# A change to a kernel

A Trainium2 kernel in raw Bass. Each change is traced through the code before it is run; then its result is given, and at the end why.

## The inputs

From the reference program:

~~~python
kernel_name = 'mk_gnn_resnorm_d2_gnn_r8_608ab7'
~~~

The reference program's inputs, by name, type and shape:

~~~text
x: float32 [1250, 512]
src: int32 [21250]
dst: int32 [21250]
edge_attr_128: float32 [21250, 128]
edge_attr_4: float32 [21250, 4]
edge_attr_8: float32 [21250, 8]
L0_gnn_W_up0: float32 [128, 128]
L0_gnn_W_up1: float32 [128, 128]
L0_gnn_W_mlp1: float32 [8, 64]
L0_gnn_W_mlp2: float32 [64, 64]
L0_gnn_W_mlp3: float32 [64, 64]
L0_gnn_W_mlp4: float32 [64, 512]
L0_gnn_W_out0: float32 [256, 128]
L0_gnn_W_out1: float32 [256, 128]
L1_gnn_We: float32 [3, 128, 512]
L1_gnn_be: float32 [3, 512]
L1_gnn_eps: float32 [3]
L1_gnn_W1: float32 [3, 512, 512]
L1_gnn_b1: float32 [3, 512]
L1_gnn_W2: float32 [3, 512, 512]
L1_gnn_b2: float32 [3, 512]
L1_gnn_gamma: float32 [3, 512]
L1_gnn_beta: float32 [3, 512]
L1_gnn_Wf: float32 [512, 512]
L1_gnn_bf: float32 [512]
~~~

## The kernel

This version passes the check below. Parts that the changes do not touch are left out, as marked.

~~~python
from contextlib import ExitStack
import concourse.bass as bass
from concourse import mybir
ALU = mybir.AluOpType
ACT = mybir.ActivationFunctionType
AX_X = mybir.AxisListType.X
F32 = mybir.dt.float32
F32R = mybir.dt.float32r
BF16 = mybir.dt.bfloat16
I32 = mybir.dt.int32
P = 128
QT = 4
RT = 3
QE = QT * P
SILU_2MOM = 1.679177
AVG_NEIGHBORS = 10.0
# ... lines 17 to 23 stand in the diff
    ET = src_t.shape[1]
    NQ = ET // QT
    L = We.shape[0]
    MUL = W_up0.shape[0]
    HID = W_m2.shape[0]
    RB = W_m1.shape[0]
    FC = D // P
    PAIRS = NT // 2
    LAST_ROWS = N - (NT - 1) * P
    assert MUL == P and D == 512 and NT % 2 == 0 and 2 * HID == P and ea_t.shape[0] == P
    table_up = nc.dram_tensor("table_up", (NP, D), F32, kind="Internal").ap()
    table_h = nc.dram_tensor("table_h", (NP, D), F32, kind="Internal").ap()
    ea_parts = nc.dram_tensor("ea_parts", (ET, P, 2 * P), F32, kind="Internal").ap()
    with ExitStack() as ctx:
        def sb(name, shape, dt=F32):
            return ctx.enter_context(nc.sbuf_tensor(name, shape, dt))
        def sem(name):
            return ctx.enter_context(nc.semaphore(name))
        bank = [ctx.enter_context(nc.psum_tensor(f"bank{k}", [P, 512], F32)) for k in range(8)]
        src_idx = sb("src_idx", [P, ET], I32)
# ... lines 44 to 49 left out
        zeros = sb("zeros", [P, 512], BF16)
        minus_half = sb("minus_half", [P, 1])
        ranges = sb("ranges", [1, L * NT * RANGE_WORDS], I32)
        h_now = sb("h_now", [P, NT, D])
        h_first = sb("h_first", [P, NT, D])
        sums = sb("sums", [P, NT, 2 * D])
# ... lines 56 to 66 stand in the diff
        ef_sb = sb("ef_sb", [2 * RB, QE // 2])
        mlp_h = sb("mlp_h", [P, 3, QE // 2])
        x_in = pre[:, 0:2, :]
        x_all = sums[:].rearrange("p a n -> p (a n)")[:, 0:4 * NP].rearrange("p (c n) -> p c n", c=4)
        m_in, m_t = msg[:, 0:2, :], msg[:, 2:4, :]
        g_in = msg[:, 0, :].rearrange("p (b n) -> p b n", b=2)
        g_t = msg[:, 1, :].rearrange("p (b n) -> p b n", b=2)
        z_in = msg[:, 2, :].rearrange("p (b n) -> p b n", b=2)
        z_t = msg[:, 3, :].rearrange("p (b n) -> p b n", b=2)
# ... lines 76 to 80 left out
        ea_raw = pre[:, 3, :]
        ea_split = ea_slot[:].rearrange("p t n -> p (t n)")
# ... lines 83 to 86 left out
        wm4 = sb("wm4", [P, 4 * MUL])
        wo0 = sb("wo0", [P, 2, P])
        wo1 = sb("wo1", [P, 2, P])
        we_raw = sb("we_raw", [P, D])
        we_hi = sb("we_hi", [P, D], F32R)
        we_lo = sb("we_lo", [P, D], F32R)
        w1_sb = sb("w1_sb", [P, FC, D])
        w2_sb = sb("w2_sb", [P, FC, D])
        b1_bc = sb("b1_bc", [P, D])
        b2_bc = sb("b2_bc", [P, D])
        gamma_bc = sb("gamma_bc", [P, D])
        beta_bc = sb("beta_bc", [P, D])
        be_bc = sb("be_bc", [P, D])
# ... lines 100 to 122 left out
        s_er = sem("ea_raw_loaded")
        s_es_hi, s_es_lo = sem("ea_hi_made"), sem("ea_lo_made")
        s_esw = sem("ea_parts_written")
        s_ef = sem("ef_loaded")
        s_mlp, s_silu = sem("mlp_multiplied"), sem("silu_done")
        s_tpw = sem("tpw_multiplied")
        s_g0 = [sem(f"first_gathered{j}") for j in range(QT)]
# ... lines 130 to 135 stand in the diff
                                              sem("mt_saved_dve"), sem("projected"))
        s_ln0, s_rs0, s_h0, s_h0c, s_rows0 = (sem("first_var_made"), sem("first_rstd_made"), sem("first_h_made"),
                                              sem("first_h_copied"), sem("first_rows_ready"))
        s_n0 = sem("first_chain")
        s_tbl = sem("table_rows_written")
        s_we, s_lw = sem("we_loaded"), sem("layer_weights_loaded")
        s_wsp = sem("we_split")
        s_ea = [sem(f"ea_loaded{j}") for j in range(QT)]
        s_g1 = [sem(f"gathered{j}") for j in range(QT)]
        s_idx1 = sem("idx_copied")
# ... lines 146 to 151 stand in the diff
            sem("z_transposed"), sem("zt_saved"), sem("w2_multiplied"))
        s_yb, s_yr, s_var, s_rs, s_n1, s_rows = (sem("y_made"), sem("y_relu"), sem("var_made"), sem("rstd_made"),
                                                 sem("node_chain"), sem("rows_ready"))
        s_wf, s_fi, s_ftr, s_ft, s_fm = (sem("wf_loaded"), sem("f_copied"), sem("f_transposed"), sem("ft_saved"),
                                         sem("wf_multiplied"))
        s_fvar, s_frs, s_fn, s_frows, s_out = (sem("f_var_made"), sem("f_rstd_made"), sem("f_chain"),
                                               sem("out_rows_ready"), sem("out_written"))
        block = ctx.enter_context(nc.Block())
        def node_range(eng, row, words):
            low = [0, 1, -L * NT * NQ, 0]
            high = [L * NT * NQ, L * NT * NQ, NQ, ET]
            return [eng.value_load(ranges[0:1, bass.ds(row * RANGE_WORDS + k, 1)], min_val=low[k], max_val=high[k])
                    for k in range(words)]
        def quad_of(step, off):
            return nc.s_assert_within(step + off, 0, NQ - 1,
                                      skip_runtime_bounds_check_because="the ranges are made of quads 0 .. NQ-1")
        def row_block(buffer, t, left):
            return buffer[:, bass.ds(t, 1), left:left + D].rearrange("p a n -> p (a n)")
        def rows_of(table, t):
            return table[bass.ds(t * P, P), :]
        @block.sync
        def _(sp):
# ... lines 174 to 179 left out
            sp.dma_start(wm4[0:HID, :], W_m4).then_inc(s_w0, 16)
            sp.dma_start(wm4[HID:P, :], W_m4).then_inc(s_w0, 16)
            sp.dma_start(wo0[:], W_out0.rearrange("(c p) n -> p c n", p=P)).then_inc(s_w0, 16)
# ... lines 183 to 188 stand in the diff
                sp.dma_start(wm2[g * HID:(g + 1) * HID, g * HID:(g + 1) * HID], W_m2).then_inc(s_wb, 16)
                sp.dma_start(wm3[g * HID:(g + 1) * HID, g * HID:(g + 1) * HID], W_m3).then_inc(s_wb, 16)
            sp.wait_ge(s_rng, 1)
            with sp.Fori(0, PAIRS) as i:
                for b in range(2):
                    start, end, off = node_range(sp, i * 2 + b, 3)
                    with sp.Fori(start, end) as step:
                        sp.wait_ge(s_mlp, step * 3 + 1)
                        sp.nop(nofuse=True)
                        sp.dma_start(ef_sb[:], ef_t[:, bass.ds(quad_of(step, off) * (QE // 2), QE // 2)]).then_inc(s_ef, 16)
                        sp.wait_ge(s_es_lo, step + 1)
                        sp.nop(nofuse=True)
                        sp.dma_start(ea_raw[:], ea_t[:, bass.ds(quad_of(step, off) * QE, QE)]).then_inc(s_er, 16)
            last_end = sp.value_load(ranges[0:1, (NT - 1) * RANGE_WORDS + 1:(NT - 1) * RANGE_WORDS + 2],
                                     min_val=1, max_val=L * NT * NQ)
# ... lines 204 to 206 left out
            with sp.Fori(0, PAIRS) as i:
                for b in range(2):
                    t = i * 2 + b
                    sp.wait_ge(s_h0, t + 1)
                    sp.nop(nofuse=True)
                    sp.dma_start(x_in[:, b, :], rows_of(x, t)).then_inc(s_x[b], 16)
                for b in range(2):
                    t = i * 2 + b
                    sp.wait_ge(s_rows0, t + 1)
                    sp.nop(nofuse=True)
                    sp.dma_start(rows_of(table_h, t), sums[:, bass.ds(t, 1), 0:D].rearrange("p a n -> p (a n)")).then_inc(s_tbl, 16)
# ... lines 218 to 239 stand in the diff
                    sp.dma_start(rows_of(table_h, t), sums[:, bass.ds(t, 1), D:2 * D].rearrange("p a n -> p (a n)")).then_inc(s_tbl, 16)
            sp.dma_start(w1_sb[:], Wf.rearrange("(c p) n -> p c n", p=P)).then_inc(s_wf, 16)
            sp.dma_start(b1_bc[:], bf.partition_broadcast(P)).then_inc(s_wf, 16)
            with sp.Fori(0, NT - 1) as t:
                sp.wait_ge(s_frows, t + 3)
                sp.nop(nofuse=True)
                sp.dma_start(rows_of(out, t), sums[:, bass.ds(t, 1), 0:D].rearrange("p a n -> p (a n)")).then_inc(s_out, 16)
            sp.wait_ge(s_frows, NT + 2)
# ... lines 248 to 250 left out
            sp.wait_ge(s_tbl, 16 * NT * (L + 1))
        @block.gpsimd
        def _(pool):
            nc.gpsimd.iota(iota_int, [[1, NP]], base=0, channel_multiplier=0).then_inc(s_iota, 1)
            nc.gpsimd.iota(q_int, [[0, NT], [1, NQ]], base=1, channel_multiplier=0).then_inc(s_iota, 1)
            nc.gpsimd.memset(ones[:], 1.0).then_inc(s_const, 1)
            nc.gpsimd.memset(zeros[:], 0.0).then_inc(s_const, 1)
            nc.gpsimd.memset(minus_half[:], -0.5).then_inc(s_const, 1)
# ... lines 259 to 275 stand in the diff
            with pool.Fori(0, PAIRS) as i:
# ... lines 277 to 284 stand in the diff
                    nc.gpsimd.tensor_tensor(rstd[:, b:b + 1], var_eps[:, b:b + 1], minus_half[:], ALU.pow).then_inc(s_rs0, 1)
            with pool.Fori(0, L) as l:
                pool.wait_ge(s_tbl, (l + 1) * (16 * NT))
                pool.nop(nofuse=True)
                with pool.Fori(0, PAIRS) as i:
# ... lines 290 to 297 stand in the diff
                        nc.gpsimd.tensor_tensor(rstd[:, b:b + 1], var_eps[:, b:b + 1], minus_half[:], ALU.pow).then_inc(s_rs, 1)
            with pool.Fori(0, PAIRS) as i:
                for b in range(2):
                    pool.wait_ge(s_fvar, i * 2 + b + 3)
                    nc.gpsimd.tensor_tensor(rstd[:, b:b + 1], var_eps[:, b:b + 1], minus_half[:], ALU.pow).then_inc(s_frs, 1)
        @block.tensor
        def _(pe):
            def up_project(t):
                if t >= 4:
                    pe.wait_ge(s_up_ev, t - 3)
                for c in range(4):
                    last = nc.tensor.matmul(bank[4 + t % 4][:, c * P:(c + 1) * P], x_all[:, c, t * P:(t + 1) * P],
# ... lines 310 to 317 left out
            for k in range(4):
                w = NT * ET // 4
                nc.tensor.matmul(bank[k][0:1, 0:w], ones[:, 0:1], ind_flat[:, k * w:(k + 1) * w],
# ... lines 321 to 325 left out
            def mlp(layer, at):
                if layer == 0:
                    pe.wait_ge(s_ef, at * 16 + 16)
                pe.wait_ge(s_silu, at * 3 + 3 + layer)
# ... lines 330 to 370 stand in the diff
                for c in range(8):
                    last = nc.tensor.transpose(bank[2 * b + c // 4][:, (c % 4) * P:(c % 4 + 1) * P],
                                               m_in[:, b, c * P:(c + 1) * P], ident[:])
                last.then_inc(s_mtr, 1)
            def project(t, b):
                pe.wait_ge(s_mt_a, t + 1)
                pe.wait_ge(s_mt_d, t + 1)
                pe.wait_ge(s_h0, t + 1)
# ... lines 379 to 381 left out
                for o, c, w, half in pairs:
                    last = nc.tensor.matmul(bank[4 + b][:, o * P:(o + 1) * P], m_t[:, b, c * P:(c + 1) * P],
                                            w[:, half, :], start=(half == 0), stop=(half == 1))
                last.then_inc(s_prj, 1)
            pe.wait_ge(s_acc0, NT + 2)
            for b in range(2):
                transpose_sums(b, b)
            with pe.Fori(0, PAIRS - 1) as i:
                for b in range(2):
                    project(i * 2 + b, b)
# ... lines 392 to 406 stand in the diff
                    last = nc.tensor.transpose(bank[dst_bank][:, c * P:(c + 1) * P], source[:, c * P:(c + 1) * P], ident[:])
                last.then_inc(done, 1)
            def dense(dst_bank, source_t, w, done):
                for c in range(FC):
                    last = nc.tensor.matmul(bank[dst_bank][:, :], source_t[:, c * P:(c + 1) * P], w[:, c, :],
                                            start=(c == 0), stop=(c == FC - 1))
                last.then_inc(done, 1)
# ... lines 414 to 438 stand in the diff
                    pe.wait_ge(s_gi, n + 1)
                    transposes(b, g_in[:, b, :], s_gtr)
                def times_w1(n, b):
                    pe.wait_ge(s_gt, n + 1)
                    dense(2 + b, g_t[:, b, :], w1_sb, s_z1)
                def transpose_z(n, b):
                    pe.wait_ge(s_zi, n + 1)
                    transposes(4 + b, z_in[:, b, :], s_ztr)
                def times_w2(n, b):
                    pe.wait_ge(s_zt, n + 1)
                    pe.wait_ge(s_yb, n + 1)
# ... lines 450 to 483 left out
        def _(act):
# ... lines 485 to 496 left out
            def silu(layer, at):
                act.wait_ge(s_mlp, at * 3 + 4 + layer)
                if layer == 2:
                    act.wait_ge(s_tpw, at * QT + QT)
                scale = float(RB) ** -0.5 if layer == 0 else SILU_2MOM * float(HID) ** -0.5
                nc.scalar.activation(mlp_h[:, layer, :], bank[2 + layer % 2][:, 0:QE // 2], ACT.Silu,
                                     scale=scale).then_inc(s_silu, 1)
            for layer in range(3):
                silu(layer, 0)
            with act.Fori(0, PAIRS) as i:
                for b in range(2):
# ... lines 508 to 525 stand in the diff
                                                     .rearrange("p a c -> p (a c)"))
# ... lines 527 to 533 stand in the diff
                    last.then_inc(s_acc0, 1)
            def copy_sums(t, b):
                act.wait_ge(s_mtr, t + 1)
                nc.scalar.copy(m_in[:, b, 0:D], sums[:, bass.ds(t, 1), 0:D].rearrange("p a n -> p (a n)")).then_inc(s_mi_a, 1)
            def save_sums_t(t, b):
                act.wait_ge(s_mtr, t + 3)
                act.wait_ge(s_prj, t + 1)
                nc.scalar.copy(m_t[:, b, 0:D], bank[2 * b][:, :]).then_inc(s_mt_a, 1)
            def keep_first(t, b):
                act.wait_ge(s_h0, t + 3)
                nc.scalar.copy(h_first[:, bass.ds(t, 1), :], h_now[:, bass.ds(t, 1), :]).then_inc(s_h0c, 1)
            act.wait_ge(s_acc0, NT + 2)
# ... lines 546 to 552 left out
                    copy_sums(t + 2, b)
                    keep_first(t, b)
            save_sums_t(NT - 1, 1)
# ... lines 556 to 561 stand in the diff
                        start, end = node_range(act, t, 2)
# ... lines 563 to 574 stand in the diff
                    act.wait_ge(s_gtr, n + 3)
                    act.wait_ge(s_z1, n + 1)
                    nc.scalar.copy(g_t[:, b, :], bank[b][:, :]).then_inc(s_gt, 1)
                def save_z_t(n, b):
                    act.wait_ge(s_ztr, n + 3)
                    act.wait_ge(s_z2, n + 1)
                    nc.scalar.activation(z_t[:, b, :], bank[4 + b][:, :], ACT.Relu).then_inc(s_zt, 1)
                def relu_y(n, b):
                    act.wait_ge(s_yb, n + 3)
# ... lines 584 to 613 left out
        def _(dve):
# ... lines 615 to 617 left out
                ins.then_inc(s_d, 1)
                dve.wait_ge(s_d, chain[0])
# ... lines 620 to 628 stand in the diff
            link(V.tensor_copy(q_up, q_int))
            dve.wait_ge(s_dst, 16)
# ... lines 631 to 686 left out
            link(V.tensor_scalar(y_attr[:], y_attr[:], SILU_2MOM * float(HID) ** -0.5, None, ALU.mult))
            dve.wait_ge(s_w0, 16 * 6)
            link(V.tensor_scalar(wo0[:, 1, :], wo0[:, 1, :], 3.0 ** -0.5, None, ALU.mult))
            link(V.tensor_scalar(eps_bc[:], eps_bc[:], 1.0, None, ALU.add))
            def one_hot(target, column, t, done):
                V.tensor_scalar(target, node_iota[:, bass.ds(t * P, P)], dst_f[:, bass.ds(column, 1)], None,
                                ALU.is_equal).then_inc(done, 1)
            dve.wait_ge(s_rng, 1)
            with dve.Fori(0, PAIRS) as i:
                for b in range(2):
                    t = i * 2 + b
# ... lines 698 to 711 stand in the diff
                            s = [gat[:, j, k * P:(k + 1) * P] for k in range(4)]
                            w = [bank[j % 2][:, k * P:(k + 1) * P] for k in range(4)]
                            dot_j = dot[:, j, :]
                            dve.wait_ge(s_g0[j], step * 16 + 16)
                            V.tensor_scalar(dot_j, s[1], y[1], None, ALU.mult).then_inc(s_dot, 1)
                            dve.wait_ge(s_tpw, tile + 1 + QT)
                            dve.wait_ge(s_p2, tile + 1)
# ... lines 719 to 735 stand in the diff
                dve.nop(nofuse=True)
                V.bn_aggr(mean_var[:, b, :], stats[:, b, :]).then_inc(counter, 1)
                dve.wait_ge(counter, base + 2)
                V.tensor_scalar(var_eps[:, b:b + 1], mean_var[:, b, 1:2], LN_EPS, None, ALU.add).then_inc(var_done, 1)
            def copy_sums(t, b):
                dve.wait_ge(s_mtr, t + 1)
                V.tensor_copy(m_in[:, b, D:2 * D], sums[:, bass.ds(t, 1), D:2 * D].rearrange("p a n -> p (a n)")).then_inc(s_mi_d, 1)
            def save_sums_t(t, b):
                dve.wait_ge(s_mtr, t + 3)
                dve.wait_ge(s_prj, t + 1)
                V.tensor_copy(m_t[:, b, D:2 * D], bank[2 * b + 1][:, :]).then_inc(s_mt_d, 1)
            def finish_first(t, b):
# ... lines 748 to 764 left out
                V.tensor_tensor(sums[:, bass.ds(t, 1), 0:D].rearrange("p a n -> p (a n)"), now, be_bc[:],
                                ALU.add).then_inc(s_rows0, 1)
            dve.wait_ge(s_acc0, NT + 2)
# ... lines 768 to 774 left out
                    copy_sums(t + 2, b)
                    finish_first(t, b)
# ... lines 777 to 797 stand in the diff
                                V.scalar_tensor_tensor(e_parts[:, j, 1, :], pre[:, j, :], 0.0,
                                                       e_parts[:, j, 0, :].bitcast(F32), ALU.max,
# ... lines 800 to 815 stand in the diff
                    V.scalar_tensor_tensor(g_in[:, b, :], row_block(h_now, t, 0), eps_bc[:, bass.ds(l, 1)],
                                           row_block(sums, t, 0), ALU.mult, ALU.add).then_inc(s_gi, 1)
                def make_z(t, b):
                    n = l * NT + t
                    dve.wait_ge(s_z1, n + 3)
                    dve.wait_ge(s_ztr, n + 1)
                    V.tensor_tensor(z_in[:, b, :], bank[2 + b][:, :], b1_bc[:], ALU.add).then_inc(s_zi, 1)
                def finish(t, b):
                    n = l * NT + t
                    y = y_buf[:, b, :]
                    dve.wait_ge(s_z2, n + 3)
                    V.tensor_tensor(y, bank[6 + b][:, :], b2_bc[:], ALU.add).then_inc(s_yb, 1)
                    dve.wait_ge(s_yr, n + 1)
                    row_stats(b, y, s_n1, n * 4, s_var)
                    V.scalar_tensor_tensor(y, y, mean_var[:, b, 0:1], gamma_bc[:], ALU.subtract, ALU.mult).then_inc(s_n1, 1)
                    dve.wait_ge(s_n1, n * 4 + 3)
                    dve.wait_ge(s_rs, n + 1)
                    V.scalar_tensor_tensor(row_block(h_now, t, 0), y, rstd[:, b:b + 1], beta_bc[:],
# ... lines 834 to 840 stand in the diff
                make_z(0, 0)
                with dve.Fori(0, PAIRS - 1) as i:
# ... lines 843 to 866 left out
def kernel(x, src, dst, edge_attr_128, edge_attr_4, edge_attr_8, L0_gnn_W_up0, L0_gnn_W_up1, L0_gnn_W_mlp1,
# ... lines 868 to 880 left out
    xp = np.pad(x, ((0, node_pad), (0, 0)))
    planes = np.stack([xp[:, :mul].T] + [xp[:, mul + m::3].T for m in range(3)])
    efp = np.pad(ef, ((0, pad), (0, 0))).reshape(quads, 2, QE // 2, ef.shape[1])
    arrays = {
        "x": xp,
        "x_planes": planes,
        "src_t": np.pad(src, (0, pad)).reshape(-1, P).T,
        "dst_t": np.pad(dst, (0, pad + QE), constant_values=-1).reshape(-1, P).T,
        "ea_t": np.pad(ea, ((0, pad), (0, 0))).T,
        "ya": np.pad(y4, ((0, pad), (0, 0))).reshape(-1, P, 4).transpose(1, 0, 2).reshape(P, -1),
# ... lines 891 to 897 stand in the diff
    arrays = {f"in_{k}": np.ascontiguousarray(v) for k, v in arrays.items()}
    nc = bacc.Bacc("TRN2", target_bir_lowering=False, num_devices=1)
# ... lines 900 to 904 left out
~~~

## The check

Each version is built for the chip and then run in the instruction-level simulator with its race detector on. The run must end, and the outputs must be finite and agree with the reference within bounds. A version can fail by a data race, a semaphore race, a deadlock, NaN or inf, wrong values, a read of memory that it has not written, or a refusal by the build. The simulator fills memory that was never written with NaN and refuses most reads of bytes that still belong to an earlier tile.

## Change 1, to the kernel above

~~~diff
--- before.py
+++ after.py
@@ -17,7 +17,7 @@
 LN_EPS = 1e-5
 RANGE_WORDS = 4
 def build(nc, x, x_planes, src_t, dst_t, ea_t, ya, ef_t, W_up0, W_up1, W_m1, W_m2, W_m3, W_m4, W_out0, W_out1,
-          We, be, be_next, eps, W1, b1, W2, b2, gamma, beta, Wf, bf, out):
+          We, We_next, be, be_next, eps, W1, b1, W2, b2, gamma, beta, Wf, bf, out):
     N, D = out.shape
     NT = x.shape[0] // P
     NP = NT * P
@@ -56,11 +56,11 @@
         idx = sb("idx", [P, QT], I32)
         gat = sb("gat", [P, QT, D])
         pre = sb("pre", [P, QT, D])
-        e_parts = sb("e_parts", [P, RT, 2, D], F32R)
+        e_parts = sb("e_parts", [P, QT, 2, D], F32R)
         e_full = sb("e_full", [P, D])
         ea_slot = sb("ea_slot", [P, QT, 2 * P], F32R)
-        hot = sb("hot", [P, QT, P])
-        hot_r = sb("hot_r", [P, RT, P], F32R)
+        hot = sb("hot", [P, QT, P], F32R)
+        hot_c = sb("hot_c", [P, QT, P], F32R)
         msg = sb("msg", [P, QT, 2 * D])
         w2s = sb("w2s", [P, QT, P])
         dot = sb("dot", [P, QT, P])
@@ -130,6 +130,8 @@
         s_idx0 = sem("first_idx_copied")
         s_msg, s_w2s, s_p2, s_dot = sem("messages_made"), sem("w2s_made"), sem("p2_made"), sem("dot_chain")
         s_hot0, s_b0 = sem("first_hot_made"), sem("first_visited")
+        s_hotc0, s_mhi, s_mlo, s_closed0 = (sem("first_carried_hot_made"), sem("msg_hi_made"), sem("msg_lo_made"),
+                                            sem("first_sums_closed"))
         s_acc0 = sem("first_acc_free")
         s_x = [sem(f"x_loaded{b}") for b in range(2)]
         s_mi_a, s_mi_d, s_mtr, s_mt_a, s_mt_d, s_prj = (sem("m_copied_act"), sem("m_copied_dve"), sem("m_transposed"), sem("mt_saved_act"),
@@ -146,6 +148,7 @@
         s_a, s_add, s_hi, s_lo, s_full = (sem("edge_multiplied"), sem("pre_made"), sem("e_hi_made"), sem("e_lo_made"),
                                           sem("e_full_made"))
         s_hot1, s_b1 = sem("hot_made"), sem("visited")
+        s_hotc1, s_closed1 = sem("carried_hot_made"), sem("sums_closed")
         s_acc1 = sem("acc_free")
         s_gi, s_gtr, s_gt, s_z1, s_zi, s_ztr, s_zt, s_z2 = (
             sem("g_made"), sem("g_transposed"), sem("gt_saved"), sem("w1_multiplied"), sem("z_made"),
@@ -183,6 +186,7 @@
             sp.dma_start(wo1[:], W_out1.rearrange("(c p) n -> p c n", p=P)).then_inc(s_w0, 16)
             sp.dma_start(eps_bc[:], eps.partition_broadcast(P)).then_inc(s_w0, 16)
             sp.dma_start(be_bc[:], be[0].partition_broadcast(P)).then_inc(s_w0, 16)
+            sp.dma_start(we_raw[:], We[0]).then_inc(s_we, 16)
             sp.wait_ge(s_blk, 3)
             for g in range(2):
                 sp.dma_start(wm1[g * RB:(g + 1) * RB, g * HID:(g + 1) * HID], W_m1).then_inc(s_wb, 16)
@@ -218,22 +222,24 @@
             sp.wait_ge(s_esw, last_end * 16 + 16)
             sp.nop(nofuse=True)
             with sp.Fori(0, L) as l:
-                sp.wait_ge(s_rows, l * NT + 1)
-                sp.nop(nofuse=True)
-                sp.dma_start(we_raw[:], We[bass.ds(l, 1), :, :].rearrange("a k n -> k (a n)")).then_inc(s_we, 16)
-                sp.dma_start(w1_sb[:], W1[bass.ds(l, 1), :, :].rearrange("a (c p) n -> p (a c) n", p=P)).then_inc(s_lw, 16)
-                sp.dma_start(w2_sb[:], W2[bass.ds(l, 1), :, :].rearrange("a (c p) n -> p (a c) n", p=P)).then_inc(s_lw, 16)
-                for tile, rows in ((b1_bc, b1), (b2_bc, b2), (gamma_bc, gamma), (beta_bc, beta), (be_bc, be_next)):
-                    sp.dma_start(tile[:], rows[bass.ds(l, 1), :].rearrange("a n -> (a n)").partition_broadcast(P)).then_inc(s_lw, 16)
                 with sp.Fori(0, PAIRS) as i:
                     for b in range(2):
                         start, end, off = node_range(sp, l * NT + i * 2 + b, 3)
                         with sp.Fori(start, end) as step:
                             for j in range(QT):
-                                sp.wait_ge(s_a, step * QT + j + 1)
+                                sp.wait_ge(s_a, (step + l) * QT + j + 1)
                                 sp.nop(nofuse=True)
                                 sp.dma_start(ea_slot[:, j, :].bitcast(F32), ea_parts[bass.ds(quad_of(step, off) * QT + j, 1), :, :]
                                              .rearrange("t p n -> p (t n)")).then_inc(s_ea[j], 16)
+                done = sp.value_load(ranges[0:1, bass.ds((l * NT + NT - 1) * RANGE_WORDS + 1, 1)],
+                                     min_val=1, max_val=L * NT * NQ)
+                for j in range(QT):
+                    sp.wait_ge(s_a, (done + l) * QT + j + 1)
+                    sp.nop(nofuse=True)
+                    sp.dma_start(ea_slot[:, j, :].bitcast(F32), ea_parts[j, :, :]).then_inc(s_ea[j], 16)
+                sp.wait_ge(s_wsp, l * 2 + 2)
+                sp.nop(nofuse=True)
+                sp.dma_start(we_raw[:], We_next[bass.ds(l, 1), :, :].rearrange("a k n -> k (a n)")).then_inc(s_we, 16)
                 with sp.Fori(0, NT) as t:
                     sp.wait_ge(s_rows, l * NT + t + 2)
                     sp.nop(nofuse=True)
@@ -259,17 +265,19 @@
             pool.wait_ge(s_const, 3)
             nc.gpsimd.affine_select(out=ident[:], in_=ones[:], compare_op=ALU.is_equal, fill=0.0, base=0,
                                     pattern=[[-1, P]], channel_multiplier=1).then_inc(s_const, 1)
-            def gather(table, column, count, j, freed, copied, landed):
-                pool.wait_ge(freed, count + j + 1)
-                nc.gpsimd.tensor_copy(idx[:, j:j + 1], src_idx[:, bass.ds(column + j, 1)]).then_inc(copied, 1)
-                pool.wait_ge(copied, count + j + 1)
-                pool.nop(nofuse=True)
-                pool.indirect_dma_start(out=gat[:, j, :], out_offset=None, in_=table,
-                                        in_offset=bass.IndirectOffsetOnAxis(ap=idx[:, j:j + 1], axis=0)
-                                        ).then_inc(landed[j], 16)
+            def gather_quad(table, column, count, freed, copied, landed):
+                for j in range(0, QT, 2):
+                    pool.wait_ge(freed, count * QT + j + 2)
+                    nc.gpsimd.tensor_copy(idx[:, j:j + 2], src_idx[:, bass.ds(column + j, 2)]).then_inc(copied, 1)
+                    pool.wait_ge(copied, count * (QT // 2) + j // 2 + 1)
+                    pool.nop(nofuse=True)
+                    for k in range(j, j + 2):
+                        pool.indirect_dma_start(out=gat[:, k, :], out_offset=None, in_=table,
+                                                in_offset=bass.IndirectOffsetOnAxis(ap=idx[:, k:k + 1], axis=0)
+                                                ).then_inc(landed[k], 16)
             nc.gpsimd.memset(msg[:], 0.0).then_inc(s_msg, QT)
             nc.gpsimd.memset(e_full[:], 0.0).then_inc(s_full, 1)
-            nc.gpsimd.memset(e_parts[:].rearrange("p a c n -> p (a c n)").bitcast(F32), 0.0).then_inc(s_lo, RT)
+            nc.gpsimd.memset(e_parts[:].rearrange("p a c n -> p (a c n)").bitcast(F32), 0.0).then_inc(s_mlo, QT)
             pool.wait_ge(s_rng, 1)
             pool.wait_ge(s_src, 16)
             pool.wait_ge(s_up_w, 32)
@@ -277,8 +285,7 @@
                 for b in range(2):
                     start, end, off = node_range(pool, i * 2 + b, 3)
                     with pool.Fori(start, end) as step:
-                        for j in range(QT):
-                            gather(table_up, quad_of(step, off) * QT, step * QT, j, s_msg, s_idx0, s_g0)
+                        gather_quad(table_up, quad_of(step, off) * QT, step, s_msg, s_idx0, s_g0)
             with pool.Fori(0, PAIRS) as i:
                 for b in range(2):
                     pool.wait_ge(s_ln0, i * 2 + b + 1)
@@ -290,8 +297,7 @@
                     for b in range(2):
                         start, end, off = node_range(pool, l * NT + i * 2 + b, 3)
                         with pool.Fori(start, end) as step:
-                            for j in range(QT):
-                                gather(table_h, quad_of(step, off) * QT, step * QT, j, s_add, s_idx1, s_g1)
+                            gather_quad(table_h, quad_of(step, off) * QT, step, s_add, s_idx1, s_g1)
                 with pool.Fori(0, PAIRS) as i:
                     for b in range(2):
                         pool.wait_ge(s_var, l * NT + i * 2 + b + 1)
@@ -330,41 +336,59 @@
                 w = (wm1, wm2, wm3)[layer]
                 rhs = ef_sb[:] if layer == 0 else mlp_h[:, layer - 1, :]
                 nc.tensor.matmul(bank[2 + layer % 2][:, 0:QE // 2], w[:], rhs, start=True, stop=True).then_inc(s_mlp, 1)
-            def visit_first(b, j, step, count, stop):
-                pe.wait_ge(s_msg, step * QT + j + 1)
-                pe.wait_ge(s_p2, step * QT + j + 1)
-                pe.wait_ge(s_hot0, count * QT + j + 1)
-                for c in range(2):
-                    last = nc.tensor.matmul(bank[4 + 2 * b + c][:, :], hot[:, j, :], msg[:, j, c * D:(c + 1) * D],
-                                            start=False, stop=stop)
-                last.then_inc(s_b0, 1)
+            def path_weights(step, j):
+                g, half = j // 2, j % 2
+                if j == 0:
+                    pe.wait_ge(s_silu, step * 3 + 6)
+                pe.wait_ge(s_msg, step * QT + j + 3)
+                nc.tensor.matmul(bank[j % 2][:, :], mlp_h[g * HID:(g + 1) * HID, 2, half * P:(half + 1) * P],
+                                 wm4[g * HID:(g + 1) * HID, :], start=True, stop=True).then_inc(s_tpw, 1)
+            def visit_first(b, j, one_hots):
+                h = one_hots[:, j, :]
+                nc.tensor.matmul(bank[4 + 2 * b][:, :], h.bitcast(F32), msg[:, j, 0:D], start=False, stop=False)
+                nc.tensor.matmul(bank[5 + 2 * b][:, :], h, e_parts[:, j, 1, :], start=False, stop=False)
+                nc.tensor.matmul(bank[5 + 2 * b][:, :], h, e_parts[:, j, 0, :], start=False, stop=False).then_inc(s_b0, 1)
+            def own_visit_first(b, j, step):
+                pe.wait_ge(s_hot0, step * QT + j + 1)
+                pe.wait_ge(s_mlo, step * QT + j + 1 + QT)
+                visit_first(b, j, hot)
             def open_sums(banks):
                 for k in banks:
                     nc.tensor.matmul(bank[k][:, :], zeros[:, 0:P], zeros[:, :], start=True, stop=False)
+            def close_sums(banks, done):
+                for k in banks:
+                    last = nc.tensor.matmul(bank[k][:, :], zeros[:, 0:P], zeros[:, :], start=False, stop=True)
+                last.then_inc(done, 1)
             pe.wait_ge(s_wb, 16 * 6)
             pe.wait_ge(s_up_ev, NT)
             pe.wait_ge(s_rng, 1)
             for layer in range(3):
                 mlp(layer, 0)
+            for j in range(2):
+                path_weights(0, j)
             with pe.Fori(0, PAIRS) as i:
                 for b in range(2):
                     t = i * 2 + b
                     start, end = node_range(pe, t, 2)
                     pe.wait_ge(s_acc0, t + 1)
                     open_sums((4 + 2 * b, 5 + 2 * b))
+                    for j in range(QT):
+                        pe.wait_ge(s_hotc0, t * QT + j + 1)
+                        pe.wait_ge(s_mlo, start * QT + j + 1)
+                        visit_first(b, j, hot_c)
                     with pe.Fori(start, end) as step:
-                        for j in range(QT):
-                            g, half = j // 2, j % 2
-                            if j == 0:
-                                pe.wait_ge(s_silu, step * 3 + 6)
-                            pe.wait_ge(s_msg, step * QT + j + 3)
-                            nc.tensor.matmul(bank[j % 2][:, :], mlp_h[g * HID:(g + 1) * HID, 2, half * P:(half + 1) * P],
-                                             wm4[g * HID:(g + 1) * HID, :], start=True, stop=True).then_inc(s_tpw, 1)
-                            visit_first(b, j, step, step + t, False)
-                            if j < 3:
-                                mlp(j, step + 1)
-                    for j in range(QT):
-                        visit_first(b, j, end, end + t, j == QT - 1)
+                        mlp(0, step + 1)
+                        path_weights(step, 2)
+                        mlp(1, step + 1)
+                        path_weights(step, 3)
+                        mlp(2, step + 1)
+                        own_visit_first(b, 0, step)
+                        path_weights(step + 1, 0)
+                        own_visit_first(b, 1, step)
+                        path_weights(step + 1, 1)
+                        own_visit_first(b, 2, step)
+                        own_visit_first(b, 3, step)
+                    close_sums((4 + 2 * b, 5 + 2 * b), s_closed0)
             def transpose_sums(t, b):
                 pe.wait_ge(s_mi_a, t + 1)
                 pe.wait_ge(s_mi_d, t + 1)
@@ -392,15 +416,22 @@
                     transpose_sums(i * 2 + b + 2, b)
             for b in range(2):
                 project(NT - 2 + b, b)
-            def visit(b, j, step, count, stop):
-                pe.wait_ge(s_hot1, count * QT + j + 1)
+            def edge_products(at, count, j):
+                pe.wait_ge(s_ea[j], count * 16 + 16)
+                pe.wait_ge(s_add, at * QT + j + 1)
+                for k, (a, w) in enumerate(((1, we_hi), (0, we_lo), (0, we_hi))):
+                    last = nc.tensor.matmul(bank[j][:, :], ea_slot[:, j, a * P:(a + 1) * P], w[:],
+                                            start=(k == 0), stop=(k == 2))
+                last.then_inc(s_a, 1)
+            def visit(b, j, step, one_hots):
+                h = one_hots[:, j, :]
                 if j < RT:
                     pe.wait_ge(s_lo, step * RT + j + 1)
-                    nc.tensor.matmul(bank[4 + b][:, :], hot_r[:, j, :], e_parts[:, j, 1, :], start=False, stop=False)
-                    last = nc.tensor.matmul(bank[4 + b][:, :], hot_r[:, j, :], e_parts[:, j, 0, :], start=False, stop=stop)
+                    nc.tensor.matmul(bank[4 + b][:, :], h, e_parts[:, j, 1, :], start=False, stop=False)
+                    last = nc.tensor.matmul(bank[4 + b][:, :], h, e_parts[:, j, 0, :], start=False, stop=False)
                 else:
                     pe.wait_ge(s_full, step + 1)
-                    last = nc.tensor.matmul(bank[4 + b][:, :], hot[:, j, :], e_full[:], start=False, stop=stop)
+                    last = nc.tensor.matmul(bank[4 + b][:, :], h.bitcast(F32), e_full[:], start=False, stop=False)
                 last.then_inc(s_b1, 1)
             def transposes(dst_bank, source, done):
                 for c in range(FC):
@@ -414,25 +445,25 @@
             pe.wait_ge(s_h0, NT + 2)
             with pe.Fori(0, L) as l:
                 pe.wait_ge(s_wsp, l * 2 + 2)
-                pe.wait_ge(s_rows, l * NT + 1)
                 pe.nop(nofuse=True)
+                first_step = node_range(pe, l * NT, 1)[0]
+                for j in range(QT):
+                    edge_products(first_step, first_step + l, j)
                 with pe.Fori(0, PAIRS) as i:
                     for b in range(2):
                         t = l * NT + i * 2 + b
                         start, end = node_range(pe, t, 2)
                         pe.wait_ge(s_acc1, t + 1)
                         open_sums((4 + b,))
+                        for j in range(QT):
+                            pe.wait_ge(s_hotc1, t * QT + j + 1)
+                            visit(b, j, start, hot_c)
                         with pe.Fori(start, end) as step:
                             for j in range(QT):
-                                pe.wait_ge(s_ea[j], step * 16 + 16)
-                                pe.wait_ge(s_add, step * QT + j + 1)
-                                for k, (a, w) in enumerate(((1, we_hi), (0, we_lo), (0, we_hi))):
-                                    last = nc.tensor.matmul(bank[j][:, :], ea_slot[:, j, a * P:(a + 1) * P], w[:],
-                                                            start=(k == 0), stop=(k == 2))
-                                last.then_inc(s_a, 1)
-                                visit(b, j, step, step + t, False)
-                        for j in range(QT):
-                            visit(b, j, end, end + t, j == QT - 1)
+                                edge_products(step + 1, step + 1 + l, j)
+                                pe.wait_ge(s_hot1, step * QT + j + 1)
+                                visit(b, j, step + 1, hot)
+                        close_sums((4 + b,), s_closed1)
                 pe.wait_ge(s_lw, l * (16 * 7) + 16 * 7)
                 pe.nop(nofuse=True)
                 def transpose_g(n, b):
@@ -508,18 +539,9 @@
                     t = i * 2 + b
                     start, end, off = node_range(act, t, 3)
                     with act.Fori(start, end) as step:
-                        act.wait_ge(s_er, step * 16 + 16)
-                        act.wait_ge(s_esw, step * 16 + 16)
-                        nc.scalar.copy(ea_split.rearrange("p (t c n) -> p t c n", t=QT, c=2)[:, :, 0, :],
-                                       ea_raw[:].rearrange("p (t n) -> p t n", t=QT)).then_inc(s_es_hi, 1)
                         for j in range(QT):
-                            if j == 2:
-                                act.wait_ge(s_es_lo, step + 2)
-                                act.nop(nofuse=True)
-                                act.dma_start(ea_parts[bass.ds(quad_of(step, off) * QT, QT), :, :].rearrange("t p n -> p t n"),
-                                              ea_split.bitcast(F32).rearrange("p (t n) -> p t n", t=QT)).then_inc(s_esw, 16)
                             act.wait_ge(s_w2s, step * QT + j + 1)
-                            act.wait_ge(s_b0, (step + t) * QT + j + 5)
+                            act.wait_ge(s_b0, (step + t) * QT + j + 1 + 2 * QT)
                             for m in range(3):
                                 last = nc.scalar.mul(msg[:, j, (2 + m) * P:(3 + m) * P], w2s[:, j, :],
                                                      y_attr[:, bass.ds(quad_of(step, off) * QT + j, 1), 1 + m:2 + m]
@@ -527,7 +549,19 @@
                             last.then_inc(s_p2, 1)
                             if j < 3:
                                 silu(j, step + 1)
-                    act.wait_ge(s_b0, (end + t) * QT + 8)
+                            act.wait_ge(s_msg, step * QT + j + 1 + QT)
+                            act.wait_ge(s_p2, step * QT + j + 1 + QT)
+                            nc.scalar.copy(e_parts[:, j, 0, :], msg[:, j, D:2 * D]).then_inc(s_mhi, 1)
+                            if j == 1:
+                                act.wait_ge(s_er, step * 16 + 16)
+                                act.wait_ge(s_esw, step * 16 + 16)
+                                nc.scalar.copy(ea_split.rearrange("p (t c n) -> p t c n", t=QT, c=2)[:, :, 0, :],
+                                               ea_raw.rearrange("p (t n) -> p t n", t=QT)).then_inc(s_es_hi, 1)
+                        act.wait_ge(s_es_lo, step + 2)
+                        act.nop(nofuse=True)
+                        act.dma_start(ea_parts[bass.ds(quad_of(step, off) * QT, QT), :, :].rearrange("t p n -> p t n"),
+                                      ea_split.bitcast(F32).rearrange("p (t n) -> p t n", t=QT)).then_inc(s_esw, 16)
+                    act.wait_ge(s_closed0, t + 1)
                     for c in range(2):
                         last = nc.scalar.copy(sums[:, bass.ds(t, 1), c * D:(c + 1) * D].rearrange("p a n -> p (a n)"),
                                               bank[4 + 2 * b + c][:, :])
@@ -556,6 +590,12 @@
             for b in range(2):
                 keep_first(NT - 2 + b, b)
             with act.Fori(0, L) as l:
+                act.wait_ge(s_rows, l * NT + 1)
+                act.nop(nofuse=True)
+                act.dma_start(w1_sb[:], W1[bass.ds(l, 1), :, :].rearrange("a (c p) n -> p (a c) n", p=P)).then_inc(s_lw, 16)
+                act.dma_start(w2_sb[:], W2[bass.ds(l, 1), :, :].rearrange("a (c p) n -> p (a c) n", p=P)).then_inc(s_lw, 16)
+                for tile, rows in ((b1_bc, b1), (b2_bc, b2), (gamma_bc, gamma), (beta_bc, beta), (be_bc, be_next)):
+                    act.dma_start(tile[:], rows[bass.ds(l, 1), :].rearrange("a n -> (a n)").partition_broadcast(P)).then_inc(s_lw, 16)
                 with act.Fori(0, PAIRS) as i:
                     for b in range(2):
                         t = l * NT + i * 2 + b
@@ -563,12 +603,12 @@
                         with act.Fori(start, end) as step:
                             for j in range(QT):
                                 act.wait_ge(s_add, step * QT + j + 1 + QT)
-                                act.wait_ge(s_b1, (step + t) * QT + j + 5)
+                                act.wait_ge(s_b1, (step + t) * QT + j + 1 + 2 * QT)
                                 if j < RT:
                                     nc.scalar.activation(e_parts[:, j, 0, :], pre[:, j, :], ACT.Relu).then_inc(s_hi, 1)
                                 else:
                                     nc.scalar.activation(e_full[:], pre[:, j, :], ACT.Relu).then_inc(s_full, 1)
-                        act.wait_ge(s_b1, (end + t) * QT + 8)
+                        act.wait_ge(s_closed1, t + 1)
                         nc.scalar.copy(sums[:, bass.ds(i * 2 + b, 1), 0:D].rearrange("p a n -> p (a n)"),
                                        bank[4 + b][:, :]).then_inc(s_acc1, 1)
                 def save_g_t(n, b):
@@ -620,9 +660,9 @@
             V = nc.vector
             for k, w in enumerate((wm1, wm2, wm3)):
                 V.memset(w[:], 0.0).then_inc(s_blk, 1)
-            for s, n in ((s_es_lo, 1), (s_esw, 16), (s_mlp, 3), (s_silu, 3), (s_tpw, QT),
-                         (s_p2, QT), (s_b0, QT), (s_acc0, 2), (s_mtr, 2), (s_prj, 2), (s_h0, 2), (s_rows, 1), (s_a, QT),
-                         (s_add, QT), (s_b1, QT), (s_acc1, 2), (s_gtr, 2), (s_z1, 2), (s_ztr, 2), (s_z2, 2), (s_yb, 2), (s_ftr, 2), (s_fm, 2), (s_fvar, 2), (s_frows, 2)):
+            for s, n in ((s_lo, RT), (s_es_lo, 1), (s_esw, 16), (s_mlp, 3), (s_silu, 3), (s_tpw, QT),
+                         (s_p2, QT), (s_b0, 2 * QT), (s_acc0, 2), (s_mtr, 2), (s_prj, 2), (s_h0, 2), (s_rows, 1), (s_a, QT),
+                         (s_add, QT), (s_b1, 2 * QT), (s_acc1, 2), (s_gtr, 2), (s_z1, 2), (s_ztr, 2), (s_z2, 2), (s_yb, 2), (s_ftr, 2), (s_fm, 2), (s_fvar, 2), (s_frows, 2)):
                 dve.sem_inc(s, n)
             dve.wait_ge(s_iota, 2)
             link(V.tensor_copy(node_iota[:], iota_int))
@@ -698,14 +738,13 @@
                     start, end, off, carried = node_range(dve, t, 4)
                     for j in range(QT):
                         dve.wait_ge(s_b0, (start + t) * QT + j + 1)
-                        one_hot(hot[:, j, :], carried + j, t, s_hot0)
+                        one_hot(hot_c[:, j, :], carried + j, t, s_hotc0)
                     with dve.Fori(start, end) as step:
+                        def low_part(j):
+                            dve.wait_ge(s_mhi, step * QT + j + 1)
+                            V.tensor_tensor(e_parts[:, j, 1, :], msg[:, j, D:2 * D], e_parts[:, j, 0, :].bitcast(F32),
+                                            ALU.subtract).then_inc(s_mlo, 1)
                         for j in range(QT):
-                            if j == 1:
-                                parts = ea_split.rearrange("p (t c n) -> p t c n", t=QT, c=2)
-                                dve.wait_ge(s_es_hi, step + 1)
-                                V.tensor_tensor(parts[:, :, 1, :], ea_raw[:].rearrange("p (t n) -> p t n", t=QT),
-                                                parts[:, :, 0, :].bitcast(F32), ALU.subtract).then_inc(s_es_lo, 1)
                             tile = step * QT + j
                             column = quad_of(step, off) * QT + j
                             y = [y_attr[:, bass.ds(column, 1), k:k + 1].rearrange("p a c -> p (a c)") for k in range(4)]
@@ -719,17 +758,24 @@
                             V.tensor_tensor(w2s[:, j, :], w[1], s[0], ALU.mult).then_inc(s_w2s, 1)
                             dve.wait_ge(s_dot, tile * 3 + 1)
                             V.scalar_tensor_tensor(dot_j, s[2], y[2], dot_j, ALU.mult, ALU.add).then_inc(s_dot, 1)
-                            dve.wait_ge(s_b0, (step + t) * QT + j + 5)
+                            dve.wait_ge(s_b0, (step + t) * QT + j + 1 + 2 * QT)
                             one_hot(hot[:, j, :], column, t, s_hot0)
                             V.scalar_tensor_tensor(msg[:, j, 0:P], w[0], y[0], s[0], ALU.mult, ALU.mult)
                             dve.wait_ge(s_dot, tile * 3 + 2)
                             V.scalar_tensor_tensor(dot_j, s[3], y[3], dot_j, ALU.mult, ALU.add).then_inc(s_dot, 1)
-                            dve.wait_ge(s_dot, tile * 3 + 3)
-                            V.tensor_tensor(msg[:, j, P:2 * P], w[3], dot_j, ALU.mult)
                             V.scalar_tensor_tensor(msg[:, j, 5 * P:8 * P].rearrange("p (m u) -> p m u", m=3),
                                                    w[2].unsqueeze(1).to_broadcast([P, 3, P]), y[0],
                                                    gat[:, j, P:4 * P].rearrange("p (m u) -> p m u", m=3),
-                                                   ALU.mult, ALU.mult).then_inc(s_msg, 1)
+                                                   ALU.mult, ALU.mult)
+                            dve.wait_ge(s_dot, tile * 3 + 3)
+                            V.tensor_tensor(msg[:, j, P:2 * P], w[3], dot_j, ALU.mult).then_inc(s_msg, 1)
+                            if j >= 1:
+                                low_part(j - 1)
+                        parts = ea_split.rearrange("p (t c n) -> p t c n", t=QT, c=2)
+                        dve.wait_ge(s_es_hi, step + 1)
+                        V.tensor_tensor(parts[:, :, 1, :], ea_raw.rearrange("p (t n) -> p t n", t=QT),
+                                        parts[:, :, 0, :].bitcast(F32), ALU.subtract).then_inc(s_es_lo, 1)
+                        low_part(QT - 1)
             def row_stats(b, source, counter, base, var_done):
                 V.bn_stats(stats[:, b, :], source).then_inc(counter, 1)
                 dve.wait_ge(counter, base + 1)
@@ -777,21 +823,22 @@
             save_sums_t(NT - 1, 1)
             for b in range(2):
                 finish_first(NT - 2 + b, b)
+            def split_we():
+                V.tensor_copy(we_hi[:], we_raw[:]).then_inc(s_wsp, 1)
+                dve.wait_ge(s_wsp, wsp_wait)
+                V.tensor_tensor(we_lo[:], we_raw[:], we_hi[:].bitcast(F32), ALU.subtract).then_inc(s_wsp, 1)
+            wsp_wait = 1
+            dve.wait_ge(s_we, 16)
+            split_we()
             with dve.Fori(0, L) as l:
-                dve.wait_ge(s_we, l * 16 + 16)
-                V.tensor_copy(we_hi[:], we_raw[:]).then_inc(s_wsp, 1)
-                dve.wait_ge(s_wsp, l * 2 + 1)
-                V.tensor_tensor(we_lo[:], we_raw[:], we_hi[:].bitcast(F32), ALU.subtract).then_inc(s_wsp, 1)
                 with dve.Fori(0, PAIRS) as i:
                     for b in range(2):
                         node_tile = i * 2 + b
                         t = l * NT + node_tile
                         start, end, off, carried = node_range(dve, t, 4)
-                        def hot_slot(j):
-                            return hot_r[:, j, :] if j < RT else hot[:, j, :]
                         for j in range(QT):
                             dve.wait_ge(s_b1, (start + t) * QT + j + 1)
-                            one_hot(hot_slot(j), carried + j, node_tile, s_hot1)
+                            one_hot(hot_c[:, j, :], carried + j, node_tile, s_hotc1)
                         with dve.Fori(start, end) as step:
                             def low_part(j):
                                 dve.wait_ge(s_hi, step * RT + j + 1)
@@ -800,16 +847,20 @@
                                                        ALU.subtract).then_inc(s_lo, 1)
                             for j in range(QT):
                                 dve.wait_ge(s_g1[j], step * 16 + 16)
-                                dve.wait_ge(s_a, step * QT + j + 1 + QT)
+                                dve.wait_ge(s_a, (step + l) * QT + j + 1 + QT)
                                 if j >= RT:
                                     dve.wait_ge(s_full, step + 1)
                                 else:
                                     dve.wait_ge(s_lo, step * RT + j + 1)
                                 V.tensor_tensor(pre[:, j, :], bank[j][:, :], gat[:, j, :], ALU.add).then_inc(s_add, 1)
-                                dve.wait_ge(s_b1, (step + t) * QT + j + 5)
-                                one_hot(hot_slot(j), quad_of(step, off) * QT + j, node_tile, s_hot1)
+                                dve.wait_ge(s_b1, (step + t) * QT + j + 1 + 2 * QT)
+                                one_hot(hot[:, j, :], quad_of(step, off) * QT + j, node_tile, s_hot1)
                                 if j >= 1:
                                     low_part(j - 1)
+                dve.wait_ge(s_we, l * 16 + 32)
+                dve.wait_ge(s_acc1, l * NT + NT + 2)
+                wsp_wait = l * 2 + 3
+                split_we()
                 def make_g(t, b):
                     n = l * NT + t
                     dve.wait_ge(s_gtr, n + 1)
@@ -834,7 +885,6 @@
                                            ALU.mult, ALU.add).then_inc(s_n1, 1)
                     dve.wait_ge(s_n1, n * 4 + 4)
                     V.tensor_tensor(row_block(sums, t, D), row_block(h_now, t, 0), be_bc[:], ALU.add).then_inc(s_rows, 1)
-                dve.wait_ge(s_acc1, l * NT + NT + 2)
                 dve.wait_ge(s_lw, l * (16 * 7) + 16 * 7)
                 for b in range(2):
                     make_g(b, b)
@@ -891,7 +941,7 @@
         "ef_t": efp.transpose(1, 3, 0, 2).reshape(2 * ef.shape[1], -1),
         "W_up0": L0_gnn_W_up0, "W_up1": L0_gnn_W_up1, "W_m1": L0_gnn_W_mlp1, "W_m2": L0_gnn_W_mlp2,
         "W_m3": L0_gnn_W_mlp3, "W_m4": L0_gnn_W_mlp4, "W_out0": L0_gnn_W_out0, "W_out1": L0_gnn_W_out1,
-        "We": L1_gnn_We, "be": L1_gnn_be, "be_next": np.roll(np.asarray(L1_gnn_be), -1, axis=0), "eps": L1_gnn_eps,
+        "We": L1_gnn_We, "We_next": np.roll(np.asarray(L1_gnn_We), -1, axis=0), "be": L1_gnn_be, "be_next": np.roll(np.asarray(L1_gnn_be), -1, axis=0), "eps": L1_gnn_eps,
         "W1": L1_gnn_W1, "b1": L1_gnn_b1, "W2": L1_gnn_W2, "b2": L1_gnn_b2, "gamma": L1_gnn_gamma,
         "beta": L1_gnn_beta, "Wf": L1_gnn_Wf, "bf": L1_gnn_bf,
     }
~~~

### Trace

1. Hunks in order.
   - Signature: `We_next` is added.
   - Buffers: `e_parts` grows from RT to QT, `hot` becomes F32R, and `hot_r` gives way to `hot_c` [P,QT,P].
   - Semaphores: new `s_hotc0`, `s_mhi`, `s_mlo`, `s_closed0`, `s_hotc1`, `s_closed1`.
   - SP: `We[0]` is preloaded. The layer-weight loads leave SP. The `s_a` waits use `step + l`. One extra `ea_slot` round per layer and a `We_next` load are added.
   - Pool: `gather_quad` copies two index columns. The `e_parts` memset now raises `s_mlo`.
   - PE phase 1: `path_weights`, split `visit_first`, `close_sums`, carried visits through `hot_c`.
   - PE layers: `edge_products` run one step ahead. The `s_rows` wait is removed.
   - ACT: high parts of messages, a moved `ea_split` copy and store, layer-weight DMAs on its own queue.
   - DVE: initial counts (`s_lo` 3, `s_b0` and `s_b1` 8), `low_part`, reordered messages, `split_we`, moved `s_acc1` wait.
   - Host: `We_next` is `We` rolled by -1.

2. Do the phase 1 visit counts hold? Each tile does 4 carried visits and 4 per step, and `s_b0` starts at 8. At t=0, step=0, j=0 the wait is 9, the first carried visit. At t=0, step=1, j=2 it is 4+3+8=15, the 7th visit, which is step 0's own j=2. At t=1, start=3, j=0 it is (3+1)*4+9=25, the 17th: 4 carried, 12 own, then the new carried one. Exact, so `msg`, `hot` and `e_parts` slots are free when rewritten.

3. `hot_c` is rewritten after `s_b0 >= (start + t) * QT + j + 1`, which is two rounds slack. With at least one step in tile t-1, DVE has already waited in that step for that tile's carried visits. The lines that build the ranges are left out.

4. Does PE see complete messages? `own_visit_first` waits `s_mlo >= step*4+j+5`, with 4 from the memset. `low_part` waits `s_mhi`; the ACT copy waits `s_msg` and `s_p2`. So all eight column blocks are written first. At step 0 the carried visit reads memset zeros: `path_weights(0, 1)` has waited `s_msg >= 4`, and `s_mlo` gives 4. Closed.

5. Banks 0 and 1. `path_weights(step,2)` at step 0 waits `s_msg >= 5`, tile 0 consumed; (0,3) waits 6; (1,0) waits 7, tile 2; (1,1) waits 8, tile 3. `silu(2, step+1)` waits `s_tpw >= (step+1)*4+4`, which with start 4 means `path_weights(step,3)` has read `mlp_h`. Good.

6. Is there a cycle in phase 1? PE `mlp(1,1)` needs `silu(0,1)`, which needs `mlp(0,1)` and `w2s` of tile 0, both earlier. DVE `low_part(0)` comes after tile 1, whose path weight is already issued. ACT copies `ea_raw` after j=1, then makes highs 2 and 3, and only then waits `s_es_lo`. DVE makes the ea low part before `low_part(3)`. SP's `ef` for step+1 needs only the ea low part of step-1. The extra `ef` load at the end would sit in left-out lines 204 to 206, unchanged by the diff. No cycle is visible.

7. Gathers: `s_msg >= count*4+j+2` with start 4 means both slots of the previous quad are consumed, and `copied` counts 2 per quad. Both `idx` columns were read by DMAs whose data was already used. Closed.

8. Layer edge loop. With l=1 and first step S, counts start at S+1, because layer 0 made one extra round at count S. SP waits `s_a >= (S+1)*4+j+1`, start 4, so that extra product at S is done. The extra load at `done` matches `edge_products(step + 1, step + 1 + l, j)` on the last step. PE's visit j at step 0 waits `s_lo >= 4+j`, DVE's `low_part(j)` after add j+1. That add needs product j+1, made one step earlier. At j=3 it needs `s_full >= 2`, an ACT write after add 3. No deadlock.

9. The PE wait on `s_rows` is gone. Could products overwrite banks 0 to 3 while the previous layer's MLP reads them? `times_w1` waits `s_gt` for every n (banks 0, 1 read) and `transpose_z` waits `s_zi` (banks 2, 3 read). Banks 4 and 5 are covered by `s_zt` before `times_w2`. Closed without `s_rows`.

10. `we_hi` and `we_lo` are rewritten after `s_acc1 >= l*NT+NT+2`, which follows `s_closed1`, behind all products in PE order. `s_wsp` goes 2, 3, 4; `wsp_wait` is 3 at l=0; PE at l=1 waits 4. `we_raw` is reloaded after `s_wsp >= l*2+2`. Good.

11. Layer weights on ACT. The new lines are `act.wait_ge(s_rows, l * NT + 1)` and then seven `act.dma_start`, the last writing `be_bc` from `be_next`. What does the wait give at l=0? DVE's opening list has `(s_rows, 1)`, so `s_rows >= 1` holds at kernel start and proves nothing. For l=1 the value is NT+1, all rows of layer 0, which covers every reader.

12. Who still reads `be_bc` then? DVE's `finish_first` ends with `V.tensor_tensor(sums[...], now, be_bc[:], ALU.add).then_inc(s_rows0, 1)`. ACT's last statement before the loop is `keep_first(NT - 2 + b, b)`, with `act.wait_ge(s_h0, t + 3)`, that is `s_h0 >= NT+2` for t=NT-1. `s_h0` is named "first_h_made" and gates ACT's copy of `h_now`. The add reads that h (`now`) and signals only `s_rows0`. The `s_h0` increments are in left-out lines 748 to 764, but the add's own completion increment is `s_rows0`, which ACT does not wait for.

13. Did the old code have that order? SP had passed `sp.wait_ge(s_rows0, t + 1)` for every t to NT-1 before the same loads, so its `s_rows` wait was harmless at l=0. Moving the loads to ACT drops that. No data path restores it: ACT's queue has no wait on `s_rows0` or on `s_tbl` before the loop. The Trainium skill's overview says engines run in parallel and are ordered only through semaphores. So the DMA write of `be_bc` is unordered with the last add. In time the DMA probably lands later, so the value may survive, but the ordering is absent.

14. Remaining places. `e_parts` and `e_full` are finite at the first layer's carried visit. `hot` bitcast to F32 meets F32 `msg`, and F32R meets F32R, so the operands match. Space grows 4 KiB for `e_parts` plus 0.5 KiB for hots; the total cannot be formed because allocations are left out.

15. The pipelined counts close. The fault met first, independent of the data, is the unordered write of `be_bc` by ACT's DMA at l=0 against DVE's last `finish_first` add. The forecast is a data race reported on `be_bc`.

Verdict before the run: it fails with a data race (chance of passing: 23 in 100).

### Result

The version failed with a data race.

~~~text
RaceCondition: Single-core race (core 0)
WRITE(be_bc) without proper synchronization with prior op READ(be_bc) which is DVE instruction #1757, but this WRITE is only synchronized with DVE instructions through #1756. The current op is SDMA packets on HWDGE queue of Activation (qActDynamicHW) engines 0,1,2,3,4,5,6,7,8,9,10,11,12,13,14,15 (#53 on engine 0).
Prior Instruction I-4231 : DVE TensorTensor wait:S[m_copied_act]>=10 out=[dt.float32@sums_set+9216:[[10240, 128], [1, 512]]] in=[dt.float32@h_now_set+4608:[[5120, 128], [1, 512]], dt.float32@be_bc_set:[[512, 128], [1, 512]]] op=AluOpType.add  update:S[first_rows_ready]++1
Current Instruction I-2850 : ACT DMACopy out=[dt.float32@be_bc_set:[[512, 128], [1, 512]], R64[Activation_bcreg0_lo:Activation_bcreg0_hi]] in=[dt.float32@in_be_next_set:R[Activation_tmp_2844][[0, 128], [1, 512]], R64[Activation_bcreg0_lo:Activation_bcreg0_hi]] queue=qActDynamicHW mode=Copy oob_is_err=True cce_op=AluOpType.bypass single_packet=False ant_dge_precooked=True  update:S[layer_weights_loaded]+=16
~~~

## Trying a fix

Trace steps 11 to 13 found this. DVE instruction #1757, I-4231, is the last `finish_first` add, reading `be_bc` and raising `first_rows_ready`. ACT's load I-2850 is ordered only through #1756, since `s_rows >= 1` holds from the start at l=0. ACT needs `s_rows0 >= NT`.

~~~diff
--- before.py
+++ after.py
@@ -590,4 +590,6 @@
             for b in range(2):
                 keep_first(NT - 2 + b, b)
+            act.wait_ge(s_rows0, NT)
+            act.nop(nofuse=True)
             with act.Fori(0, L) as l:
                 act.wait_ge(s_rows, l * NT + 1)
~~~

`s_rows0` has no opening count and each of the NT `finish_first` adds raises it once, so NT covers the last read of `be_bc`. DVE needs nothing from ACT after `keep_first`, so no cycle appears. At l=1 `s_rows >= NT+1` already covers the readers. The layer loops, the one-step-ahead products and `split_we` remain the risk, because the race may have hidden a later fault; their counts close on paper. Chance of passing: 82 in 100.

The patched version passed the check.

The run confirms that `s_rows0 >= NT` closes the reported race and that no later fault fails the check on these inputs; the patched version was not run on a chip. It cures the fault. All seven loads now wait, though only `be_bc` needs it at l=0. The forecast's "DVE needs nothing from ACT after `keep_first`" holds only up to the last first-phase add: in the layers DVE waits on `s_hi`, `s_full` and `s_lw`.

## Why change 1 failed

The deciding rule is in the Trainium skill's overview: engines run in parallel and are ordered only by semaphores. Before the change SP issued these loads after `sp.wait_ge(s_rows0, t + 1)` for each t, up to NT, so its own queue had already passed the last add.

The hazard is real on a chip. The skill's DMA page gives about 0.6 µs to the first byte for a DMA issued from ACT, and six loads, two of them of 1 MiB, are issued ahead of this one on the same queue, so harm in practice is unlikely but not excluded; not run.

The trace in hindsight. The forecast before the first run was right, by the right cause: steps 11 to 13 hold and name the pair that the message names. The message also settles step 12's doubt about the left-out `s_h0` increments, since ACT was ordered with DVE only up to the instruction before the add.

Step 6 is too narrow where it says that SP's `ef` load for step+1 needs only the ea low part of step-1: the load also waits on `s_mlp`, for `mlp(0, step)`, which PE issues earlier, so no cycle follows.

Steps 6 and 14 leaned on left-out lines.

To carry over. When loads move to another engine's queue, list the waits the old queue had already passed for each overwritten buffer's last reader, and check whether the new gate's semaphore has an initial count that makes its first wait empty.
